# A change to a kernel

A Trainium2 kernel in raw Bass. Each change is traced through the code before it is run; then its result is given, and at the end why.

## The inputs

The reference program's inputs, by name, type and shape:

~~~text
x: float32 [8, 256, 1024]
itok_B_3_7: int32 [8]
itok_B_0_23: int32 [8]
condB_coeff: float32 [8]
itok_B_6_15: int32 [8]
mask_Bx4096x4096_ik1: int32 [8, 1024, 1024]
L0_cond_weight: float32 [8, 1024, 1024]
L1_cond_W: float32 [1024, 1024]
L1_cond_b: float32 [1024]
L1_cond_lora_As: float32 [32, 1024, 16]
L1_cond_lora_Bs: float32 [32, 16, 1024]
L2_cond_W: float32 [1024, 1024]
L2_cond_b: float32 [1024]
L3_cond_base_weight: float32 [1024, 1024]
L3_cond_base_bias: float32 [1024]
L3_cond_lora_A_w: float32 [32, 16, 1024]
L3_cond_lora_B_w: float32 [32, 1024, 16]
~~~

## The kernel

This version passes the check below. Parts that the changes do not touch are left out, as marked.

~~~python
from contextlib import ExitStack
import concourse.bass as bass
from concourse import mybir
F32 = mybir.dt.float32
F32R = mybir.dt.float32r
I32 = mybir.dt.int32
ALU = mybir.AluOpType
ACT = mybir.ActivationFunctionType
P = 128
BATCHES, TOKENS, D = 8, 256, 1024
GROUPS, HALVES, PAIR = 2, 2, 2
QUAD = HALVES * PAIR
N = PAIR * TOKENS
KT = OT = D // P
HT = KT // 2
RANK = 16
ROWS = 2 * RANK
STACK = P // ROWS
UNIT = KT * P
BLOCK = HT * 2 * N
RAW, HI, AUX = 7, 4, 2
OWN = QUAD * OT
TILES = HALVES * OT
PRODUCTS = 14
GROUP_UNITS = 2 * (OWN + PRODUCTS)
AHEAD = 2
LORA_B_FROM = (3, 11)
FIRST_UNIT = (0, OWN, OWN + PRODUCTS, 2 * OWN + PRODUCTS)
LORA_SCALE = {1: 2.0, 3: 1.0}
LORA_FROM = 10
ORDER = [("A11", 0), ("A11", 1), ("A12", 1), ("A12", 0), ("S1", 1), ("S1", 0), ("S2", 1), ("S2", 0),
         ("S3", 1), ("S3", 0), ("S4", 1), ("S4", 0), ("A22", 1), ("A22", 0)]
AT = {p: i for i, p in enumerate(ORDER)}
SOURCE = {"A11": (0, 0), "A12": (0, 1), "S1": (1, 1), "S2": (0, 0), "S3": (1, 1), "S4": (0, 1), "A22": (1, 1)}
M_ORDER = [2, 3, 0, 1]
M_AT = {m: i for i, m in enumerate(M_ORDER)}
SUMMED = [p for p in ORDER if p[0] != "A12"]
BEGUN = {"A11": (1, 1), "S1": (2, 2), "S2": (1, 2), "S3": (2, 1)}
FINISHED = [(1, 1), (2, 2), (1, 2), (2, 1)]
LORA_ORDER = [(1, 1), (1, 2), (2, 2), (2, 1)]
T_SUMS_BEFORE = {"A11": 2, "S1": 6, "S2": 6, "S3": 8}
# ... lines 42 to 44 left out
    table = {}
    for g in range(GROUPS):
        for layer in range(4):
# ... lines 48 to 60 left out
SLOTS = block_slots()
def unit(g, layer, i):
    return GROUP_UNITS * g + FIRST_UNIT[layer] + i
def shared_layer(g, layer):
    return 2 * g + layer // 2
def split_units(g, layer, i):
    if g == 0:
        return unit(g, layer, i) + 1
    return GROUP_UNITS + (0 if layer == 0 else OWN) + i + 1
def from_memory(u):
    return u >= GROUP_UNITS and any(FIRST_UNIT[l] <= u - GROUP_UNITS < FIRST_UNIT[l] + PRODUCTS for l in (1, 3))
def hi_loads(u):
    return sum(1 for v in range(u % HI, u + 1, HI) if from_memory(v))
def spills(u, ring):
    return sum(1 for v in range(u % ring, u + 1, ring)
               if any(FIRST_UNIT[l] <= v < FIRST_UNIT[l] + PRODUCTS for l in (1, 3)))
def tile_at(j, o):
    return (1 - j) * OT + o
def own_tiles(g, layer):
    return TILES * (2 * g + layer // 2)
def begun_index(name, m):
    return m if name == "A11" else HT * list(BEGUN).index(name) + M_AT[m]
def begun_at(g, layer, c, m):
    name = next(n for n in BEGUN if BEGUN[n] == c)
    return 4 * HT * shared_layer(g, layer) + begun_index(name, m) + 1
def sum_at(g, layer, c, m):
    return 4 * HT * shared_layer(g, layer) + HT * FINISHED.index(c) + M_AT[m] + 1
def build(nc, x, ids, coeff, eye, w0, w1, w2, w2_diag, w3, mask, b1, b2, b3, a1, a3, lb1, lb3, out):
    with ExitStack() as ctx:
        top = [(nc.sbuf_base + 63) // 64 * 64]
        def sb(name, shape, dt):
            at = top[0]
            top[0] += (4 * shape[1] + 63) // 64 * 64
            return nc.alloc_sbuf_tensor_at(name, shape, dt, offset=at)
        def sb_two(name, shape):
            at = top[0]
            return sb(name, shape, F32R), nc.alloc_sbuf_tensor_at(f"{name}_f32", shape, F32, offset=at)
        def sem(name):
            return ctx.enter_context(nc.semaphore(name))
# ... lines 100 to 106 left out
        lora_b, lora_b_raw = sb_two("lora_b", [P, QUAD * D])
        lora_h = sb("lora_h", [P, HALVES * N], F32R)
        one = sb("one", [P, P], F32)
        bias = sb("bias", [P, 3 * OT], F32)
        coeff_sb = sb("coeff_sb", [P, BATCHES], F32)
        ids_sb = sb("ids_sb", [1, GROUPS * 3 * QUAD], I32)
        warm = sb("warm", [P, 2], F32)
        banks = [ctx.enter_context(nc.psum_tensor(f"bank{i}", [P, N], F32)) for i in range(8)]
        kept_hi = [nc.dram_tensor(f"kept_hi{n}", [PRODUCTS, P, UNIT], F32, kind="Internal").ap() for n in range(2)]
        kept_lo = [nc.dram_tensor(f"kept_lo{n}", [PRODUCTS, P, UNIT], F32, kind="Internal").ap() for n in range(2)]
        kept_b = nc.dram_tensor("kept_b", [P, QUAD * D], F32, kind="Internal").ap()
        kept_diag = nc.dram_tensor("kept_diag", [P, OT * P], F32, kind="Internal").ap()
        ids_loaded = sem("ids_loaded")
        consts_loaded = sem("consts_loaded")
        raw_loaded = [sem(f"raw_loaded{s}") for s in range(RAW)]
        hi_loaded = [sem(f"hi_loaded{s}") for s in range(HI)]
        aux_loaded = [sem(f"aux_loaded{s}") for s in range(AUX)]
# ... lines 124 to 159 left out
        half_done = sem("half_done")
        sum_begun = sem("sum_begun")
        sum_done = sem("sum_done")
        lora_added = sem("lora_added")
        lora_a_hi = sem("lora_a_hi")
        lora_b_loaded = sem("lora_b_loaded")
        lora_b_top = sem("lora_b_top")
        lora_b_hi = sem("lora_b_hi")
        lora_b_lo = sem("lora_b_lo")
        lora_b_kept = sem("lora_b_kept")
        lora_b_ready = sem("lora_b_ready")
        lora_ready = sem("lora_ready")
        h_summed = sem("h_summed")
# ... lines 173 to 175 left out
        def part(s, k, h):
            return act[s][:, k * 2 * N:(k + 1) * 2 * N].rearrange("p (b h n) -> p b h n", b=PAIR, h=2)[:, :, h, :]
        def parts(s, k, h):
            return act[s][:, k * 2 * N:(k + 2) * 2 * N].rearrange("p (b h n) -> p b h n", b=2 * PAIR, h=2)[:, :, h, :]
        def val_tile(o, j):
            return val[:, (o * HALVES + j) * N:(o * HALVES + j + 1) * N]
        def first_tile(k, b):
            return val_tile(k, 1)[:, b * TOKENS:(b + 1) * TOKENS]
        def by_batch(ap):
            return ap.rearrange("p (b n) -> p b n", n=TOKENS)
        def val_tiles(o, j):
            return val[:, o * HALVES * N:(o + 2) * HALVES * N].rearrange("p (k j n) -> p k j n", k=2, j=HALVES)[
                :, :, j, :]
        def f32_pair(s, k):
            return act_f32[s][:, k * 2 * N:(k + 2) * 2 * N].rearrange(
                "p (b h n) -> p b h n", b=2 * PAIR, h=2)[:, :, 1, :]
        def f32_part(s, k):
            return act_f32[s][:, k * 2 * N:(k + 1) * 2 * N].rearrange("p (b h n) -> p b h n", b=PAIR, h=2)[:, :, 1, :]
        def raw_slot(u):
            return raw[:, (u % RAW) * UNIT:(u % RAW + 1) * UNIT]
        def lo_slot(u):
            return w_lo[:, (u % RAW) * UNIT:(u % RAW + 1) * UNIT]
        def hi_slot(u):
            return w_hi[:, (u % HI) * UNIT:(u % HI + 1) * UNIT]
        def aux_slot(s):
            return aux[:, s * UNIT:(s + 1) * UNIT]
        def diagonal(ap, half):
            return ap[:, half * 2 * P:half * 2 * P + HT * P + 2 * P].rearrange("p (m c) -> p m c", c=P)[:, 0:6:5, :]
        def bank_sets(layer):
            return (banks[0:4], banks[4:8]) if layer == 1 else (banks[4:8], banks[0:4])
        def own_bank(layer, t):
            return banks[(t + (4 if layer == 2 else 0)) % 8]
        @block.sync
        def _(sp):
            def pick(table, i):
                return table[bass.ds(i, 1), :, :].rearrange("a p n -> (a p) n")
            def row_of(g, kind, entries, b):
                at = (g * 3 + kind) * QUAD + b
                return sp.value_load(ids_sb[0:1, at:at + 1], min_val=0, max_val=entries - 1)
            def rows_of(g, kind, entries):
                return [row_of(g, kind, entries, b) for b in range(QUAD)]
            def slot_free(u):
                if u >= RAW:
                    sp.wait_ge(units_done, u - RAW + 1)
                    if spills(u - RAW, RAW) != (spills(u - 2 * RAW, RAW) if u >= 2 * RAW else 0):
                        sp.wait_ge(spilled_lo[u % RAW], 16 * spills(u - RAW, RAW))
            def load_unit(u, src):
                slot_free(u)
                sp.dma_start(raw_slot(u) if src.dtype == F32 else raw_slot(u).bitcast(src.dtype), src).then_inc(raw_loaded[u % RAW], 16)
            def load_lora_a(g, layer, table):
                rows = rows_of(g, 1 + layer // 2, table.shape[0])
                n = shared_layer(g, layer)
                if n:
                    sp.wait_ge(lora_ready, n)
                for b in range(QUAD):
                    sp.dma_start(lora_a_raw[:, b * KT * RANK:(b + 1) * KT * RANK], pick(table, rows[b])).then_inc(
                        lora_loaded, 16)
            def load_lora_b(g, layer, table):
                rows = rows_of(g, 1 + layer // 2, table.shape[0])
                if layer == 1:
                    sp.wait_ge(lora_b_kept, 16 * QUAD * (g + 1))
                elif g:
                    sp.wait_ge(lora_added, 4 * HT * 2 * g)
                for b in range(QUAD):
                    sp.dma_start(lora_b_raw[:, b * D:(b + 1) * D], pick(table, rows[b])).then_inc(lora_b_loaded, 16)
            def reload_lora_b(g, b):
                sp.wait_ge(lora_added, 4 * HT * (2 * g + 1))
                sp.dma_start(lora_b[:, b * D:(b + 1) * D].bitcast(F32), kept_b[:, b * D:(b + 1) * D]).then_inc(
                    lora_b_ready, 16)
            def load_own(g, i, rows):
                j, o, b = 1 - i // (OWN // 2), i % (OWN // 2) // PAIR, i % PAIR
                load_unit(unit(g, 0, i), pick(w0, rows[PAIR * j + b] * OT + o))
            def load_mask(g, i):
                j, o, b = 1 - i // (OWN // 2), i % (OWN // 2) // PAIR, i % PAIR
                load_unit(unit(g, 2, i), mask[(QUAD * g + PAIR * j + b) * OT + o, :, :])
            def load_shared(g, layer, i, w):
                name, half = ORDER[i]
                u = unit(g, layer, i)
                if g == 0:
                    if name == "S1":
                        if layer == 3:
                            sp.wait_ge(merged, OWN)
                        else:
                            sp.wait_ge(diag_kept, 16)
                        sp.dma_start(aux_slot(half), w[(2 + 0) * 2 + half, :, :]).then_inc(aux_loaded[half], 16)
                    bi, bj = SOURCE[name]
                    load_unit(u, w[(2 * bi + bj) * 2 + half, :, :])
                else:
                    slot_free(u)
                    sp.dma_start(lo_slot(u).bitcast(F32), kept_lo[layer // 2][i, :, :]).then_inc(raw_loaded[u % RAW], 16)
            def load_shared_hi(g, layer, i):
                u = unit(g, layer, i)
                sp.wait_ge(units_done, u - HI + 1)
                sp.dma_start(hi_slot(u).bitcast(F32), kept_hi[layer // 2][i, :, :]).then_inc(hi_loaded[u % HI], 16)
            def load_next(g, i, half_of_inputs, j):
                s = SLOTS[g + 1, 0][half_of_inputs, j + 1]
                sp.wait_ge(units_done, unit(g, 3, i) + 1)
                for k in range(HT):
                    o = HT * (half_of_inputs - 1) + k
                    sp.dma_start(f32_part(s, k), by_batch(x[((g + 1) * HALVES + j) * KT + o, :, :])).then_inc(
                        next_loaded[tile_at(j, o)], 16)
            sp.dma_start(ids_sb[:, :], ids).then_inc(ids_loaded, 16)
            sp.wait_ge(ids_loaded, 16)
            first_row = row_of(0, 0, w0.shape[0] // OT, PAIR)
            first_unit = pick(w0, first_row * OT)
            sp.dma_start(raw_slot(0)[:, 0:UNIT // 2], first_unit[:, 0:UNIT // 2]).then_inc(part_loaded, 16)
            sp.dma_start(raw_slot(0)[:, UNIT // 2:UNIT], first_unit[:, UNIT // 2:UNIT]).then_inc(raw_loaded[0], 16)
            load_unit(1, pick(w0, row_of(0, 0, w0.shape[0] // OT, PAIR + 1) * OT))
            for g in range(GROUPS):
                rows = rows_of(g, 0, w0.shape[0] // OT)
                for i in range(2, OWN):
                    load_own(g, i, rows)
                    if i == RAW - 2 and g == 0:
                        for o in range(OT):
                            sp.dma_start(val_tile(o, 0), x[o, :, :]).then_inc(x_loaded[o], 16)
                    if i == RAW + 2:
                        load_lora_b(g, 3, lb3)
                    if i == OWN // 2 - 4:
                        load_lora_a(g, 1, a1)
                    if i == OWN // 2 + OT:
                        load_lora_b(g, 1, lb1)
                for i in range(PRODUCTS):
                    load_shared(g, 1, i, w1)
                    if g and i >= RAW - HI:
                        load_shared_hi(g, 1, i - (RAW - HI))
                for i in range(OWN):
                    load_mask(g, i)
                    if g and i < RAW - HI:
                        load_shared_hi(g, 1, PRODUCTS - (RAW - HI) + i)
                    if i == OWN // 2 - 4:
                        load_lora_a(g, 3, a3)
                    if i % HT == 0 and OT <= i < OT + QUAD * HT:
                        reload_lora_b(g, (i - OT) // HT)
                for i in range(PRODUCTS):
                    load_shared(g, 3, i, w3)
                    if g and i >= RAW - HI:
                        load_shared_hi(g, 3, i - (RAW - HI))
                    if g + 1 < GROUPS:
                        if i == 9:
# ... lines 315 to 328 left out
            for m in M_ORDER:
                o = HT * (half - 1) + m
                sp.wait_ge(sum_done, sum_at(GROUPS - 1, 3, (half, j), m))
                sp.dma_start(out[((GROUPS - 1) * HALVES + j - 1) * OT + o, :, :], val_tile(o, j - 1)).then_inc(
                    last_stored, 16)
            sp.wait_ge(last_stored, 16 * HT)
            for t in range(TILES):
                last = t in [tile_at(0, HT + m) for m in M_ORDER]
                sp.wait_ge(stored[t], 16 * (GROUPS - 1 if last else GROUPS))
        @block.gpsimd
        def _(pool):
            def spill(layer, i):
                u = unit(0, layer, i)
                pool.wait_ge(split_ready, split_units(0, layer, i))
                pool.dma_start(kept_hi[layer // 2][i, :, :], hi_slot(u).bitcast(F32)).then_inc(spilled_hi[u % HI], 16)
                pool.dma_start(kept_lo[layer // 2][i, :, :], lo_slot(u).bitcast(F32)).then_inc(spilled_lo[u % RAW], 16)
            def load_w2(g, w):
                j, o = 1 - w // OT, w % OT
                if w >= AUX:
                    pool.wait_ge(merged, OWN * g + PAIR * (w - AUX + 1))
                else:
                    pool.wait_ge(summed_weights, len(SUMMED) * g + SUMMED.index(("S4", 0)) + 1)
                pool.dma_start(aux_slot(w % AUX)[:, 0:P], kept_diag[:, o * P:(o + 1) * P]).then_inc(
                    w2_loaded[w % AUX], 16)
                pool.dma_start(aux_slot(w % AUX)[:, P:UNIT], w2[o, :, :]).then_inc(w2_loaded[w % AUX], 16)
            def keep_lora_b(g, b):
                n = 2 * QUAD * g + b + 1
                pool.wait_ge(lora_b_top, n)
                pool.wait_ge(lora_b_lo, n)
                if g:
                    pool.wait_ge(lora_b_ready, 16 * QUAD * g)
                pool.dma_start(kept_b[:, b * D:(b + 1) * D], lora_b[:, b * D:(b + 1) * D].bitcast(F32)).then_inc(
                    lora_b_kept, 16)
            def masked_weights(g, first):
                for w in range(first, TILES):
                    load_w2(g, w)
            def store(g, c, i):
                half, j = c
                m = M_ORDER[i]
                o = HT * (half - 1) + m
                t = tile_at(j - 1, o)
                pool.wait_ge(sum_done, sum_at(g, 3, c, m))
                pool.dma_start(out[(g * HALVES + j - 1) * OT + o, :, :], val_tile(o, j - 1)).then_inc(stored[t], 16)
            def reload(g, c, i):
                half, j = c
                o = HT * (half - 1) + M_ORDER[i]
                t = tile_at(j - 1, o)
                pool.wait_ge(stored[t], 16 * (g + 1))
                pool.dma_start(val_tile(o, j - 1), x[((g + 1) * HALVES + j - 1) * KT + o, :, :]).then_inc(val_loaded[t], 16)
            for k in range(HT, KT):
                pool.dma_start(first_tile(k, 0), x[KT + k, :, 0:TOKENS]).then_inc(first_loaded[0][k], 16)
            for k in range(KT):
                pool.dma_start(first_tile(k, 1), x[KT + k, :, TOKENS:N]).then_inc(first_loaded[1][k], 16)
            pool.dma_start(one[:, :], eye).then_inc(consts_loaded, 16)
            pool.dma_start(coeff_sb[:, :], coeff).then_inc(consts_loaded, 16)
            for n, b in enumerate((b1, b2, b3)):
                pool.dma_start(bias[:, n * OT:(n + 1) * OT], b).then_inc(consts_loaded, 16)
            pool.wait_ge(units_done, 1)
            pool.dma_start(aux_slot(0), w2_diag).then_inc(diag_loaded, 16)
            pool.wait_ge(diag_plus, 1)
            pool.dma_start(kept_diag, aux_slot(0)).then_inc(diag_kept, 16)
            for b in range(QUAD):
                keep_lora_b(0, b)
            for i in range(PRODUCTS):
                if i == AT["A22", 1]:
                    pool.wait_ge(diag_kept, 16)
                    for w in range(AUX):
                        load_w2(0, w)
                spill(1, i)
            masked_weights(0, AUX)
            after = {AT["S1", 0]: (1, 1), AT["S4", 1]: (2, 2), AT["A22", 1]: (1, 2)}
            for i in range(PRODUCTS):
                spill(3, i)
                if i in after:
                    for n in range(HT):
                        store(0, after[i], n)
                if i in (AT["S2", 1], AT["A22", 1]):
                    c = after[AT["S1", 0] if i == AT["S2", 1] else AT["S4", 1]]
                    for n in range(HT):
                        reload(0, c, n)
            for n in range(HT):
                reload(0, (1, 2), n)
            for n in range(HT):
                store(0, (2, 1), n)
            for n in range(HT):
                reload(0, (2, 1), n)
            for b in range(QUAD):
                keep_lora_b(1, b)
            masked_weights(1, 0)
            for c in FINISHED[:3]:
                for n in range(HT):
                    store(1, c, n)
        @block.scalar
        def _(act_e):
            def identity(dst, src, b):
                return nc.scalar.activation(dst, src, ACT.Identity, bias=b)
            def copy(dst, src, scale=1.0):
                return nc.scalar.activation(dst, src, ACT.Copy, scale=scale)
            def hi_free(u):
                if u >= HI:
                    act_e.wait_ge(units_done, u - HI + 1)
                    if spills(u - HI, HI) != (spills(u - 2 * HI, HI) if u >= 2 * HI else 0):
                        act_e.wait_ge(spilled_hi[u % HI], 16 * spills(u - HI, HI))
            def own_weight(g, i):
                u = unit(g, 0, i)
                act_e.wait_ge(raw_loaded[u % RAW], 16 * (u // RAW + 1))
                hi_free(u)
                copy(hi_slot(u), raw_slot(u)).then_inc(hi_ready, 1)
            def shared_weight(layer, i):
                u = unit(0, layer, i)
                name, half = ORDER[i]
                if ORDER[i] in SUMMED:
                    act_e.wait_ge(summed_weights, len(SUMMED) * (layer // 2) + SUMMED.index(ORDER[i]) + 1)
                else:
                    act_e.wait_ge(raw_loaded[u % RAW], 16 * (u // RAW + 1))
                hi_free(u)
                src = aux_slot(half) if name in ("S1", "S2") else raw_slot(u)
                copy(hi_slot(u), src).then_inc(hi_ready, 1)
            def sign(g, i):
                u = unit(g, 2, i)
                act_e.wait_ge(raw_loaded[u % RAW], 16 * (u // RAW + 1))
                nc.scalar.activation(raw_slot(u), raw_slot(u).bitcast(I32), ACT.Copy,
                                     scale=2.0, bias=-1.0).then_inc(sign_ready, 1)
            def merged_weight(g, i):
                u = unit(g, 2, i)
                act_e.wait_ge(merged, OWN * g + i + 1)
                hi_free(u)
                copy(hi_slot(u), raw_slot(u)).then_inc(hi_ready, 1)
            def masked_drain(g, t):
                j, o = 1 - t // OT, t % OT
                act_e.wait_ge(units_done, unit(g, 2, 2 * t + 1) + 1)
                identity(val_tile(o, j), own_bank(2, t)[:, :],
                         bias[:, OT + o:OT + o + 1]).then_inc(own_drained, 1)
            def result_hi(g, layer, t):
                j, o = 1 - t // OT, t % OT
                act_e.wait_ge(own_drained, own_tiles(g, layer) + t + 1)
                s = SLOTS[g, layer + 1][o // HT + 1, j + 1]
                copy(part(s, o % HT, 0), by_batch(val_tile(o, j))).then_inc(own_hi, 1)
            def first_part_hi(k, b):
                act_e.wait_ge(first_loaded[b][k], 16)
                s = SLOTS[0, 0][k // HT + 1, 2]
                copy(part(s, k % HT, 0)[:, b, :], first_tile(k, b)).then_inc(first_hi, 1)
            def second_hi(o):
                act_e.wait_ge(x_loaded[o], 16)
                s = SLOTS[0, 0][o // HT + 1, 1]
                copy(part(s, o % HT, 0), by_batch(val_tile(o, 0))).then_inc(x_hi, 1)
            def next_hi(t):
                j, o = 1 - t // OT, t % OT
                act_e.wait_ge(next_loaded[t], 16)
                s = SLOTS[1, 0][o // HT + 1, j + 1]
                copy(part(s, o % HT, 0), f32_part(s, o % HT)).then_inc(x_hi, 1)
            def sum_hi(g, n):
                half, j = FINISHED[n // HT]
                m = M_ORDER[n % HT]
                act_e.wait_ge(sum_done, sum_at(g, 1, (half, j), m))
                s = SLOTS[g, 2][half, j]
                copy(part(s, m, 0), by_batch(val_tile(HT * (half - 1) + m, j - 1))).then_inc(c_hi, 1)
            def t_part_hi(g, layer, n, i):
                act_e.wait_ge(t_summed, 8 * shared_layer(g, layer) + 2 * n + i + 1)
                s = SLOTS[g, layer][f"T{n + 1}"]
                copy(parts(s, 2 * i, 0), f32_pair(s, 2 * i)).then_inc(t_hi, 1)
            def begin_sum(g, layer, name, m):
                a, b = bank_sets(layer)
                half, j = BEGUN[name]
                i = AT[name, m // 2]
                if m % 2:
                    act_e.wait_ge(units_done, unit(g, layer, i) + 1)
                else:
                    act_e.wait_ge(half_done, PRODUCTS * shared_layer(g, layer) + i + 1)
                act_e.wait_ge(t_summed, 8 * shared_layer(g, layer) + T_SUMS_BEFORE[name])
                o = HT * (half - 1) + m
                identity(val_tile(o, j - 1), (b if name == "S1" else a)[m][:, :],
                         bias[:, (layer - 1) * OT + o:(layer - 1) * OT + o + 1]).then_inc(sum_begun, 1)
            def lora_a_part(g, layer):
                n = shared_layer(g, layer)
                act_e.wait_ge(lora_loaded, 16 * QUAD * (n + 1))
                copy(lora_a[:, :].rearrange("p (k h r) -> p k h r", h=2, r=RANK)[:, :, 0, :],
                     lora_a_raw[:, :].rearrange("p (k r) -> p k r", r=RANK)).then_inc(lora_a_hi, 1)
            def lora_b_part(g, layer, b):
                n = 2 * QUAD * g + (QUAD if layer == 1 else 0) + b
                cols = slice(b * D, (b + 1) * D)
                act_e.wait_ge(lora_b_loaded, 16 * (n - b + QUAD))
                if n:
                    act_e.wait_ge(lora_b_lo, n)
                copy(lora_h[P // 2:P, :], lora_b_raw[P // 2:P, cols], LORA_SCALE[layer]).then_inc(lora_b_hi, 1)
                copy(lora_b[0:P // 2, cols], lora_b_raw[0:P // 2, cols], LORA_SCALE[layer]).then_inc(lora_b_top, 1)
            def product_hi(g, layer, j):
                n = 2 * shared_layer(g, layer) + 1 - j
                act_e.wait_ge(h_summed, n + 1)
                act_e.wait_ge(lora_b_lo, 2 * QUAD * (g + 1))
                b = bank_sets(layer)[1]
                for q in (0, 2):
                    last = copy(lora_h[q * ROWS:(q + 1) * ROWS, j * N:(j + 1) * N], b[1 - j][0:ROWS, :])
                last.then_inc(h_hi, 1)
            def own_layer(g, layer):
                for t in range(TILES):
# ... lines 525 to 539 left out
                        second_hi(t)
                    if layer == 0 and g == 1 and t < HT:
                        next_hi(TILES - HT + t)
                    if t == LORA_FROM:
                        lora_a_part(g, layer + 1)
                    if layer == 0:
                        for l, first in zip((3, 1), LORA_B_FROM):
                            if first <= t < first + QUAD:
                                lora_b_part(g, l, t - first)
                if layer == 2:
                    masked_drain(g, TILES - 1)
                result_hi(g, layer, TILES - 1)
            def next_weights(g, layer, i):
                n = i + HI - 1
                if n < PRODUCTS:
# ... lines 555 to 652 left out
        def _(dve):
            tt = nc.vector.tensor_tensor
            steps = [0]
            def step(op):
                op.then_inc(weight_step, 1)
                steps[0] += 1
                dve.wait_ge(weight_step, steps[0])
            def low(u, layer_count, src):
                dve.wait_ge(hi_ready, layer_count)
                tt(lo_slot(u), src, hi_slot(u).bitcast(F32), ALU.subtract).then_inc(split_ready, 1)
            def own_weight(g, layer, i):
                u = unit(g, layer, i)
                low(u, split_units(g, layer, i), raw_slot(u))
# ... lines 666 to 673 left out
                def with_ones(ap):
                    return tt(diagonal(ap, half), diagonal(ap, half), ones, ALU.add)
# ... lines 676 to 689 left out
            def shared_weight(layer, i):
                u = unit(0, layer, i)
                name, half = ORDER[i]
                low(u, split_units(0, layer, i),
                    aux_slot(half) if name in ("S1", "S2") else raw_slot(u))
# ... lines 695 to 704 left out
            def plus_one():
                dve.wait_ge(diag_loaded, 16)
                tiles = aux_slot(0).rearrange("p (o c) -> p o c", c=P)
                tt(tiles, tiles, one[:, :].unsqueeze(1).broadcast_to([P, OT, P]), ALU.add).then_inc(diag_plus, 1)
            def drain(g, t):
                j, o = 1 - t // OT, t % OT
                dve.wait_ge(units_done, unit(g, 0, 2 * t + 1) + 1)
                if g:
                    dve.wait_ge(val_loaded[t], 16)
                tt(val_tile(o, j), own_bank(0, t)[:, :], val_tile(o, j), ALU.add).then_inc(own_drained, 1)
            def result_lo(g, layer, t):
                j, o = 1 - t // OT, t % OT
                dve.wait_ge(own_hi, own_tiles(g, layer) + t + 1)
                s = SLOTS[g, layer + 1][o // HT + 1, j + 1]
                tt(part(s, o % HT, 1), by_batch(val_tile(o, j)), part(s, o % HT, 0).bitcast(F32),
                   ALU.subtract).then_inc(own_split, 1)
            def first_part_lo(k, b):
                dve.wait_ge(first_hi, KT * b + k + 1)
                s = SLOTS[0, 0][k // HT + 1, 2]
                tt(part(s, k % HT, 1)[:, b, :], first_tile(k, b), part(s, k % HT, 0)[:, b, :].bitcast(F32),
                   ALU.subtract).then_inc(first_split, 1)
            def second_lo(o):
                dve.wait_ge(x_hi, o + 1)
                s = SLOTS[0, 0][o // HT + 1, 1]
                tt(part(s, o % HT, 1), by_batch(val_tile(o, 0)), part(s, o % HT, 0).bitcast(F32),
                   ALU.subtract).then_inc(x_split, 1)
            def next_lo(t):
                j, o = 1 - t // OT, t % OT
                dve.wait_ge(x_hi, OT + t + 1)
                s = SLOTS[1, 0][o // HT + 1, j + 1]
                tt(part(s, o % HT, 1), f32_part(s, o % HT), part(s, o % HT, 0).bitcast(F32),
                   ALU.subtract).then_inc(x_split, 1)
            def sum_lo(g, n):
                half, j = FINISHED[n // HT]
                m = M_ORDER[n % HT]
                dve.wait_ge(c_hi, 4 * HT * g + n + 1)
                s = SLOTS[g, 2][half, j]
                tt(part(s, m, 1), by_batch(val_tile(HT * (half - 1) + m, j - 1)), part(s, m, 0).bitcast(F32),
                   ALU.subtract).then_inc(c_split, 1)
            def t_sum(g, layer, n, i):
# ... lines 745 to 748 left out
                if n in (1, 3):
                    dve.wait_ge(t_summed, 8 * shared_layer(g, layer) + 2 * (n - 1 if n == 1 else 1) + i + 1)
                dst = f32_pair(slots[f"T{n + 1}"], k).rearrange("p (k b) n -> p k b n", b=PAIR)
                def tiles(o, j):
                    return val_tiles(o, j).rearrange("p k (b n) -> p k b n", b=PAIR)
                def t(n):
                    return f32_pair(slots[f"T{n}"], k).rearrange("p (k b) n -> p k b n", b=PAIR)
                a, b = ((tiles(k, 1), tiles(k, 0)), (tiles(HT + k, 1), t(1)),
                        (tiles(HT + k, 1), tiles(k, 1)), (tiles(HT + k, 0), t(2)))[n]
                tt(dst, a, b, ALU.subtract).then_inc(t_summed, 1)
            def t_lo(g, layer, n, i):
                dve.wait_ge(t_hi, 8 * shared_layer(g, layer) + 2 * n + i + 1)
                s = SLOTS[g, layer][f"T{n + 1}"]
                tt(parts(s, 2 * i, 1), f32_pair(s, 2 * i), parts(s, 2 * i, 0).bitcast(F32),
                   ALU.subtract).then_inc(t_split, 1)
            def finish_sum(g, layer, n):
                half, j = FINISHED[n // HT]
                m = M_ORDER[n % HT]
                a, b = bank_sets(layer)
                dve.wait_ge(lora_added, 4 * HT * shared_layer(g, layer) + LORA_ORDER.index((half, j)) * HT + n % HT + 1)
                if (half, j) == (1, 2):
                    i = AT["S4", m // 2]
                    if m % 2:
                        dve.wait_ge(units_done, unit(g, layer, i) + 1)
                    else:
                        dve.wait_ge(half_done, PRODUCTS * shared_layer(g, layer) + i + 1)
                dve.wait_ge(sum_begun, begun_at(g, layer, (half, j), m))
                v = val_tile(HT * (half - 1) + m, j - 1)
                tt(v, (b if (half, j) in ((1, 1), (1, 2)) else a)[m][:, :], v, ALU.add).then_inc(sum_done, 1)
            def lora_a_part(g, layer):
                dve.wait_ge(lora_a_hi, shared_layer(g, layer) + 1)
                a = lora_a[:, :].rearrange("p (k h r) -> p k h r", h=2, r=RANK)
                tt(a[:, :, 1, :], lora_a_raw[:, :].rearrange("p (k r) -> p k r", r=RANK), a[:, :, 0, :].bitcast(F32),
                   ALU.subtract).then_inc(lora_ready, 1)
            def lora_b_part(g, layer, b):
                n = 2 * QUAD * g + (QUAD if layer == 1 else 0) + b
                cols = slice(b * D, (b + 1) * D)
                dve.wait_ge(lora_b_hi, n + 1)
                nc.vector.scalar_tensor_tensor(
                    lora_b[P // 2:P, cols], lora_b_raw[P // 2:P, cols], LORA_SCALE[layer],
                    lora_h[P // 2:P, :].bitcast(F32), ALU.mult, ALU.subtract).then_inc(lora_b_lo, 1)
            def product_lo(g, layer, j):
                n = 2 * shared_layer(g, layer) + 1 - j
                dve.wait_ge(h_hi, n + 1)
                b = bank_sets(layer)[1]
                cols = slice(j * N, (j + 1) * N)
                for q in (1, 3):
                    last = tt(lora_h[q * ROWS:(q + 1) * ROWS, cols], b[1 - j][0:ROWS, :],
                              lora_h[0:ROWS, cols].bitcast(F32), ALU.subtract)
                last.then_inc(h_ready, 1)
            def weights_ahead(layer, n):
                if n + 1 < PRODUCTS:
                    shared_sum(layer, n + 1)
                shared_weight(layer, n)
            def own_layer(g, layer):
                for t in range(TILES):
# ... lines 805 to 821 left out
                        next_lo(TILES - HT + t)
                    if layer == 0 and g == 0 and t == 2:
                        plus_one()
                    if t == LORA_FROM:
                        lora_a_part(g, layer + 1)
                    if layer == 0:
                        for l, first in zip((3, 1), LORA_B_FROM):
                            if first <= t < first + QUAD:
                                lora_b_part(g, l, t - first)
                if layer == 0:
                    drain(g, TILES - 1)
                result_lo(g, layer, TILES - 1)
            def next_weights(g, layer, i):
                n = i + HI - 1
                if n < PRODUCTS:
# ... lines 837 to 952 left out
        def _(pe):
            def three(dst, u, col, moving_hi, moving_lo, start, stop, more=False):
                lhs_hi = hi_slot(u)[:, col * P:(col + 1) * P]
                lhs_lo = lo_slot(u)[:, col * P:(col + 1) * P]
                nc.tensor.matmul(dst, lhs_hi, moving_hi, start=start, stop=False, skip_group_check=more)
                nc.tensor.matmul(dst, lhs_hi, moving_lo, start=False, stop=False, skip_group_check=more)
                return nc.tensor.matmul(dst, lhs_lo, moving_hi, start=False, stop=stop, skip_group_check=more)
            def unit_ready(g, layer, i):
                u = unit(g, layer, i)
                if from_memory(u):
                    pe.wait_ge(raw_loaded[u % RAW], 16 * (u // RAW + 1))
                    pe.wait_ge(hi_loaded[u % HI], 16 * hi_loads(u))
                else:
                    pe.wait_ge(split_ready, split_units(g, layer, i))
# ... lines 967 to 999 left out
            def product(g, layer, name, m, dst, operand, start, stop):
                i = AT[name, m // 2]
                if m % 2 == 0:
                    unit_ready(g, layer, i)
                s = SLOTS[g, layer][operand]
                for k in range(HT):
                    if name == "A11" and m == 0:
                        pe.wait_ge(own_split, own_tiles(g, layer) + OT + k + 1)
                    last = three(dst[:, :], unit(g, layer, i), m % 2 * HT + k, part(s, k, 0), part(s, k, 1),
                                 start and k == 0, stop and k == HT - 1, not start)
                last.then_inc(units_done if m % 2 else half_done, 1)
# ... lines 1011 to 1020 left out
            def low_rank_out(o, j, dst):
                for b in range(PAIR):
                    at = (PAIR * j + b) * D + o * P
                    last = nc.tensor.matmul(dst[:, b * TOKENS:(b + 1) * TOKENS], lora_b[:, at:at + P],
                                            lora_h[:, j * N + b * TOKENS:j * N + (b + 1) * TOKENS],
                                            start=False, stop=True, skip_group_check=True)
                last.then_inc(lora_added, 1)
            def shared(g, layer):
                a, b = bank_sets(layer)
                n = shared_layer(g, layer)
                drained = own_tiles(g, layer)
                def begun(name, m):
                    pe.wait_ge(sum_begun, 16 * n + begun_index(name, m) + 1)
                def finished(c, m):
                    pe.wait_ge(sum_done, sum_at(g, layer, c, m))
                for m in range(HT):
                    pe.wait_ge(own_drained, drained + OT + m + 1)
                    product(g, layer, "A11", m, a[m], (1, 1), True, True)
                pe.wait_ge(lora_ready, n + 1)
                for j in (1, 0):
                    pe.wait_ge(own_drained, drained + TILES - HT + 1 - j + 1)
                    if j == 0:
                        pe.wait_ge(own_split, drained + TILES)
                    low_rank(g, layer, j, b[1 - j])
                for m in M_ORDER:
                    if m >= 2:
                        pe.wait_ge(own_drained, drained + TILES - HT + m + 1)
                    else:
                        pe.wait_ge(h_ready, 2 * n + 2)
                    product(g, layer, "A12", m, b[m], (2, 1), True, True)
                    if m >= 3:
                        pe.wait_ge(h_ready, 2 * n + 2)
                        if layer == 1:
                            pe.wait_ge(lora_b_top, 2 * QUAD * (g + 1))
                            pe.wait_ge(lora_b_lo, 2 * QUAD * (g + 1))
                        else:
                            pe.wait_ge(lora_b_ready, 16 * QUAD * (g + 1))
                        low_rank_out(2, 0, b[2])
                        low_rank_out(3, 0, b[3])
                    elif m < 2:
                        low_rank_out(m, 0, b[m])
                pe.wait_ge(t_split, 8 * n + 2)
                for m in M_ORDER:
                    finished((1, 1), m)
                    product(g, layer, "S1", m, b[m], "T1", True, True)
                pe.wait_ge(t_split, 8 * n + 4)
                for m in M_ORDER:
                    begun("A11", m)
                    product(g, layer, "S2", m, a[m], "T2", False, True)
                pe.wait_ge(t_split, 8 * n + 6)
                for m in M_ORDER:
                    begun("S2", m)
# ... lines 1073 to 1076 left out
                for m in M_ORDER:
                    product(g, layer, "S4", m, b[m], (2, 2), False, True)
                    if m == M_ORDER[0]:
                        for later in M_ORDER:
                            begun("S3", later)
                            low_rank_out(HT + later, 1, a[later])
                pe.wait_ge(t_split, 8 * n + 8)
                for m in M_ORDER:
                    finished((2, 2), m)
# ... lines 1086 to 1092 left out
def kernel(x, itok_B_3_7, itok_B_0_23, condB_coeff, itok_B_6_15, mask_Bx4096x4096_ik1, L0_cond_weight,
# ... lines 1094 to 1099 left out
    def units(w):
        w = np.asarray(w).reshape(-1, OT, P, KT, P)
        return np.ascontiguousarray(w.transpose(0, 1, 4, 3, 2)).reshape(-1, P, UNIT)
    def blocks(w):
        w = np.asarray(w).reshape(2, 2, HT // 2, P, 2, HT, P)
        return np.ascontiguousarray(w.transpose(0, 4, 1, 6, 2, 5, 3)).reshape(-1, P, UNIT)
    def diagonal_first(w):
        w = w.reshape(-1, OT, P, KT, P)
        return np.stack([np.roll(w[:, o], -o, axis=2) for o in range(OT)], axis=1).reshape(-1, P, UNIT)
# ... lines 1109 to 1112 left out
    arrays = {
# ... lines 1114 to 1122 left out
        "mask": diagonal_first(m.transpose(0, 3, 2, 1, 4)),
        "b1": np.asarray(L1_cond_b).reshape(OT, P).T,
        "b2": np.asarray(L2_cond_b).reshape(OT, P).T,
        "b3": np.asarray(L3_cond_base_bias).reshape(OT, P).T,
        "a1": np.asarray(L1_cond_lora_As).reshape(-1, KT, P, RANK).transpose(0, 2, 1, 3).reshape(-1, P, KT * RANK),
        "a3": a3.reshape(-1, RANK, KT, P).transpose(0, 3, 2, 1).reshape(-1, P, KT * RANK),
        "lb1": np.tile(np.asarray(L1_cond_lora_Bs), (1, P // RANK, 1)),
        "lb3": np.tile(np.asarray(L3_cond_lora_B_w).transpose(0, 2, 1), (1, P // RANK, 1)),
    }
    arrays = {f"{k}_dram": np.ascontiguousarray(v) for k, v in arrays.items()}
    nc = bacc.Bacc("TRN2", target_bir_lowering=False, num_devices=1)
    args = {k[:-5]: nc.dram_tensor(k, v.shape, mybir.dt.from_np(v.dtype), kind="ExternalInput").ap()
            for k, v in arrays.items()}
    args["coeff"] = args["coeff"].broadcast_to([P, BATCHES])
    out = nc.dram_tensor("out_dram", (pairs * OT, P, N), F32, kind="ExternalOutput").ap()
# ... lines 1138 to 1142 left out
~~~

## The check

Each version is built for the chip and then run in the instruction-level simulator with its race detector on. The run must end, and the outputs must be finite and agree with the reference within bounds. A version can fail by a data race, a semaphore race, a deadlock, NaN or inf, wrong values, a read of memory that it has not written, or a refusal by the build. The simulator fills memory that was never written with NaN and refuses most reads of bytes that still belong to an earlier tile.

## Change 1, to the kernel above

~~~diff
--- before.py
+++ after.py
@@ -24,7 +24,7 @@
 PRODUCTS = 14
 GROUP_UNITS = 2 * (OWN + PRODUCTS)
 AHEAD = 2
-LORA_B_FROM = (3, 11)
+LORA_B_AT = {3: 8, 1: 9}
 FIRST_UNIT = (0, OWN, OWN + PRODUCTS, 2 * OWN + PRODUCTS)
 LORA_SCALE = {1: 2.0, 3: 1.0}
 LORA_FROM = 10
@@ -114,7 +114,7 @@
         banks = [ctx.enter_context(nc.psum_tensor(f"bank{i}", [P, N], F32)) for i in range(8)]
         kept_hi = [nc.dram_tensor(f"kept_hi{n}", [PRODUCTS, P, UNIT], F32, kind="Internal").ap() for n in range(2)]
         kept_lo = [nc.dram_tensor(f"kept_lo{n}", [PRODUCTS, P, UNIT], F32, kind="Internal").ap() for n in range(2)]
-        kept_b = nc.dram_tensor("kept_b", [P, QUAD * D], F32, kind="Internal").ap()
+        kept_b = [nc.dram_tensor(f"kept_b{n}", [2, QUAD * RANK, D], F32, kind="Internal").ap() for n in range(2)]
         kept_diag = nc.dram_tensor("kept_diag", [P, OT * P], F32, kind="Internal").ap()
         ids_loaded = sem("ids_loaded")
         consts_loaded = sem("consts_loaded")
@@ -163,7 +163,6 @@
         lora_added = sem("lora_added")
         lora_a_hi = sem("lora_a_hi")
         lora_b_loaded = sem("lora_b_loaded")
-        lora_b_top = sem("lora_b_top")
         lora_b_hi = sem("lora_b_hi")
         lora_b_lo = sem("lora_b_lo")
         lora_b_kept = sem("lora_b_kept")
@@ -191,6 +190,9 @@
                 "p (b h n) -> p b h n", b=2 * PAIR, h=2)[:, :, 1, :]
         def f32_part(s, k):
             return act_f32[s][:, k * 2 * N:(k + 1) * 2 * N].rearrange("p (b h n) -> p b h n", b=PAIR, h=2)[:, :, 1, :]
+        def factors(ap, layer, at):
+            n = 2 * at + (0 if layer == 3 else 1)
+            return ap[0:QUAD * RANK, n * D:(n + 1) * D]
         def raw_slot(u):
             return raw[:, (u % RAW) * UNIT:(u % RAW + 1) * UNIT]
         def lo_slot(u):
@@ -230,18 +232,24 @@
                 for b in range(QUAD):
                     sp.dma_start(lora_a_raw[:, b * KT * RANK:(b + 1) * KT * RANK], pick(table, rows[b])).then_inc(
                         lora_loaded, 16)
-            def load_lora_b(g, layer, table):
-                rows = rows_of(g, 1 + layer // 2, table.shape[0])
+            def load_lora_b(g):
+                if g:
+                    sp.wait_ge(lora_added, 4 * HT * 2 * g)
+                for layer, table in ((3, lb3), (1, lb1)):
+                    rows = rows_of(g, 1 + layer // 2, table.shape[0])
+                    for b in range(QUAD):
+                        sp.dma_start(factors(lora_b_raw, layer, 0)[b * RANK:(b + 1) * RANK, :],
+                                     pick(table, rows[b])).then_inc(lora_b_loaded, 16)
+            def reload_lora_b(g, layer, b):
                 if layer == 1:
-                    sp.wait_ge(lora_b_kept, 16 * QUAD * (g + 1))
-                elif g:
-                    sp.wait_ge(lora_added, 4 * HT * 2 * g)
-                for b in range(QUAD):
-                    sp.dma_start(lora_b_raw[:, b * D:(b + 1) * D], pick(table, rows[b])).then_inc(lora_b_loaded, 16)
-            def reload_lora_b(g, b):
-                sp.wait_ge(lora_added, 4 * HT * (2 * g + 1))
-                sp.dma_start(lora_b[:, b * D:(b + 1) * D].bitcast(F32), kept_b[:, b * D:(b + 1) * D]).then_inc(
-                    lora_b_ready, 16)
+                    sp.wait_ge(lora_b_kept, 2 * 2 * 16 * (g + 1))
+                else:
+                    sp.wait_ge(lora_added, 4 * HT * (2 * g + 1))
+                for h in range(2):
+                    rows = lora_b[h * P // 2:(h + 1) * P // 2, b * D:(b + 1) * D].bitcast(F32)
+                    src = kept_b[layer // 2][h, b * RANK:(b + 1) * RANK, :]
+                    sp.dma_start(rows, src.unsqueeze(0).broadcast_to([P // 2 // RANK, RANK, D])).then_inc(
+                        lora_b_ready, 16)
             def load_own(g, i, rows):
                 j, o, b = 1 - i // (OWN // 2), i % (OWN // 2) // PAIR, i % PAIR
                 load_unit(unit(g, 0, i), pick(w0, rows[PAIR * j + b] * OT + o))
@@ -289,11 +297,12 @@
                         for o in range(OT):
                             sp.dma_start(val_tile(o, 0), x[o, :, :]).then_inc(x_loaded[o], 16)
                     if i == RAW + 2:
-                        load_lora_b(g, 3, lb3)
+                        load_lora_b(g)
                     if i == OWN // 2 - 4:
                         load_lora_a(g, 1, a1)
-                    if i == OWN // 2 + OT:
-                        load_lora_b(g, 1, lb1)
+                    if i == OWN - 2:
+                        for b in range(QUAD):
+                            reload_lora_b(g, 1, b)
                 for i in range(PRODUCTS):
                     load_shared(g, 1, i, w1)
                     if g and i >= RAW - HI:
@@ -305,7 +314,7 @@
                     if i == OWN // 2 - 4:
                         load_lora_a(g, 3, a3)
                     if i % HT == 0 and OT <= i < OT + QUAD * HT:
-                        reload_lora_b(g, (i - OT) // HT)
+                        reload_lora_b(g, 3, (i - OT) // HT)
                 for i in range(PRODUCTS):
                     load_shared(g, 3, i, w3)
                     if g and i >= RAW - HI:
@@ -351,14 +360,12 @@
                 pool.dma_start(aux_slot(w % AUX)[:, 0:P], kept_diag[:, o * P:(o + 1) * P]).then_inc(
                     w2_loaded[w % AUX], 16)
                 pool.dma_start(aux_slot(w % AUX)[:, P:UNIT], w2[o, :, :]).then_inc(w2_loaded[w % AUX], 16)
-            def keep_lora_b(g, b):
-                n = 2 * QUAD * g + b + 1
-                pool.wait_ge(lora_b_top, n)
-                pool.wait_ge(lora_b_lo, n)
-                if g:
-                    pool.wait_ge(lora_b_ready, 16 * QUAD * g)
-                pool.dma_start(kept_b[:, b * D:(b + 1) * D], lora_b[:, b * D:(b + 1) * D].bitcast(F32)).then_inc(
-                    lora_b_kept, 16)
+            def keep_lora_b(g):
+                for n, layer in enumerate((3, 1)):
+                    pool.wait_ge(lora_b_lo, 2 * g + n + 1)
+                    for h in range(2):
+                        pool.dma_start(kept_b[layer // 2][h, :, :], factors(lora_b_raw, layer, 1 - h)).then_inc(
+                            lora_b_kept, 16)
             def masked_weights(g, first):
                 for w in range(first, TILES):
                     load_w2(g, w)
@@ -387,8 +394,7 @@
             pool.dma_start(aux_slot(0), w2_diag).then_inc(diag_loaded, 16)
             pool.wait_ge(diag_plus, 1)
             pool.dma_start(kept_diag, aux_slot(0)).then_inc(diag_kept, 16)
-            for b in range(QUAD):
-                keep_lora_b(0, b)
+            keep_lora_b(0)
             for i in range(PRODUCTS):
                 if i == AT["A22", 1]:
                     pool.wait_ge(diag_kept, 16)
@@ -396,24 +402,25 @@
                         load_w2(0, w)
                 spill(1, i)
             masked_weights(0, AUX)
-            after = {AT["S1", 0]: (1, 1), AT["S4", 1]: (2, 2), AT["A22", 1]: (1, 2)}
             for i in range(PRODUCTS):
                 spill(3, i)
-                if i in after:
+                if i == AT["S1", 0]:
                     for n in range(HT):
-                        store(0, after[i], n)
-                if i in (AT["S2", 1], AT["A22", 1]):
-                    c = after[AT["S1", 0] if i == AT["S2", 1] else AT["S4", 1]]
+                        store(0, (1, 1), n)
+                if i == AT["S2", 1]:
                     for n in range(HT):
-                        reload(0, c, n)
-            for n in range(HT):
-                reload(0, (1, 2), n)
+                        reload(0, (1, 1), n)
+            for c in FINISHED[1:3]:
+                for n in range(HT):
+                    store(0, c, n)
+            for c in FINISHED[1:3]:
+                for n in range(HT):
+                    reload(0, c, n)
             for n in range(HT):
                 store(0, (2, 1), n)
             for n in range(HT):
                 reload(0, (2, 1), n)
-            for b in range(QUAD):
-                keep_lora_b(1, b)
+            keep_lora_b(1)
             masked_weights(1, 0)
             for c in FINISHED[:3]:
                 for n in range(HT):
@@ -504,18 +511,12 @@
                 act_e.wait_ge(lora_loaded, 16 * QUAD * (n + 1))
                 copy(lora_a[:, :].rearrange("p (k h r) -> p k h r", h=2, r=RANK)[:, :, 0, :],
                      lora_a_raw[:, :].rearrange("p (k r) -> p k r", r=RANK)).then_inc(lora_a_hi, 1)
-            def lora_b_part(g, layer, b):
-                n = 2 * QUAD * g + (QUAD if layer == 1 else 0) + b
-                cols = slice(b * D, (b + 1) * D)
-                act_e.wait_ge(lora_b_loaded, 16 * (n - b + QUAD))
-                if n:
-                    act_e.wait_ge(lora_b_lo, n)
-                copy(lora_h[P // 2:P, :], lora_b_raw[P // 2:P, cols], LORA_SCALE[layer]).then_inc(lora_b_hi, 1)
-                copy(lora_b[0:P // 2, cols], lora_b_raw[0:P // 2, cols], LORA_SCALE[layer]).then_inc(lora_b_top, 1)
+            def lora_b_part(g, layer):
+                act_e.wait_ge(lora_b_loaded, 2 * QUAD * 16 * (g + 1))
+                copy(factors(lora_b, layer, 1), factors(lora_b_raw, layer, 0), LORA_SCALE[layer]).then_inc(lora_b_hi, 1)
             def product_hi(g, layer, j):
                 n = 2 * shared_layer(g, layer) + 1 - j
                 act_e.wait_ge(h_summed, n + 1)
-                act_e.wait_ge(lora_b_lo, 2 * QUAD * (g + 1))
                 b = bank_sets(layer)[1]
                 for q in (0, 2):
                     last = copy(lora_h[q * ROWS:(q + 1) * ROWS, j * N:(j + 1) * N], b[1 - j][0:ROWS, :])
@@ -543,9 +544,9 @@
                     if t == LORA_FROM:
                         lora_a_part(g, layer + 1)
                     if layer == 0:
-                        for l, first in zip((3, 1), LORA_B_FROM):
-                            if first <= t < first + QUAD:
-                                lora_b_part(g, l, t - first)
+                        for l in (3, 1):
+                            if t == LORA_B_AT[l]:
+                                lora_b_part(g, l)
                 if layer == 2:
                     masked_drain(g, TILES - 1)
                 result_hi(g, layer, TILES - 1)
@@ -780,13 +781,11 @@
                 a = lora_a[:, :].rearrange("p (k h r) -> p k h r", h=2, r=RANK)
                 tt(a[:, :, 1, :], lora_a_raw[:, :].rearrange("p (k r) -> p k r", r=RANK), a[:, :, 0, :].bitcast(F32),
                    ALU.subtract).then_inc(lora_ready, 1)
-            def lora_b_part(g, layer, b):
-                n = 2 * QUAD * g + (QUAD if layer == 1 else 0) + b
-                cols = slice(b * D, (b + 1) * D)
-                dve.wait_ge(lora_b_hi, n + 1)
+            def lora_b_part(g, layer):
+                dve.wait_ge(lora_b_hi, 2 * g + (1 if layer == 3 else 2))
                 nc.vector.scalar_tensor_tensor(
-                    lora_b[P // 2:P, cols], lora_b_raw[P // 2:P, cols], LORA_SCALE[layer],
-                    lora_h[P // 2:P, :].bitcast(F32), ALU.mult, ALU.subtract).then_inc(lora_b_lo, 1)
+                    factors(lora_b, layer, 0), factors(lora_b_raw, layer, 0), LORA_SCALE[layer],
+                    factors(lora_b, layer, 1).bitcast(F32), ALU.mult, ALU.subtract).then_inc(lora_b_lo, 1)
             def product_lo(g, layer, j):
                 n = 2 * shared_layer(g, layer) + 1 - j
                 dve.wait_ge(h_hi, n + 1)
@@ -825,9 +824,9 @@
                     if t == LORA_FROM:
                         lora_a_part(g, layer + 1)
                     if layer == 0:
-                        for l, first in zip((3, 1), LORA_B_FROM):
-                            if first <= t < first + QUAD:
-                                lora_b_part(g, l, t - first)
+                        for l in (3, 1):
+                            if t == LORA_B_AT[l]:
+                                lora_b_part(g, l)
                 if layer == 0:
                     drain(g, TILES - 1)
                 result_lo(g, layer, TILES - 1)
@@ -1050,11 +1049,7 @@
                     product(g, layer, "A12", m, b[m], (2, 1), True, True)
                     if m >= 3:
                         pe.wait_ge(h_ready, 2 * n + 2)
-                        if layer == 1:
-                            pe.wait_ge(lora_b_top, 2 * QUAD * (g + 1))
-                            pe.wait_ge(lora_b_lo, 2 * QUAD * (g + 1))
-                        else:
-                            pe.wait_ge(lora_b_ready, 16 * QUAD * (g + 1))
+                        pe.wait_ge(lora_b_ready, 2 * 16 * QUAD * (n + 1))
                         low_rank_out(2, 0, b[2])
                         low_rank_out(3, 0, b[3])
                     elif m < 2:
@@ -1126,8 +1121,8 @@
         "b3": np.asarray(L3_cond_base_bias).reshape(OT, P).T,
         "a1": np.asarray(L1_cond_lora_As).reshape(-1, KT, P, RANK).transpose(0, 2, 1, 3).reshape(-1, P, KT * RANK),
         "a3": a3.reshape(-1, RANK, KT, P).transpose(0, 3, 2, 1).reshape(-1, P, KT * RANK),
-        "lb1": np.tile(np.asarray(L1_cond_lora_Bs), (1, P // RANK, 1)),
-        "lb3": np.tile(np.asarray(L3_cond_lora_B_w).transpose(0, 2, 1), (1, P // RANK, 1)),
+        "lb1": np.asarray(L1_cond_lora_Bs),
+        "lb3": np.asarray(L3_cond_lora_B_w).transpose(0, 2, 1),
     }
     arrays = {f"{k}_dram": np.ascontiguousarray(v) for k, v in arrays.items()}
     nc = bacc.Bacc("TRN2", target_bir_lowering=False, num_devices=1)
~~~

### Trace

1. Hunks in order.
 - `LORA_B_FROM` becomes `LORA_B_AT = {3: 8, 1: 9}`.
 - `kept_b` becomes two DRAM tensors of [2, 64, 1024].
 - Semaphore `lora_b_top` is removed.
 - `factors` is new: a 64-partition view of one 1024-column block.
 - SP: `load_lora_b(g)` loads both layers untiled; `reload_lora_b(g, layer, b)` broadcasts 16 rows to 64 partitions.
 - SP call sites: i = 9 loads, i = 30 reloads layer 1, and mask i = 8, 12, 16, 20 reload layer 3.
 - Pool: `keep_lora_b(g)` does four stores; the layer 3 stores and reloads of `out`/`val` are reordered.
 - ScalarE and VectorE: `lora_b_part(g, layer)` runs once per layer; `product_hi` loses a wait.
 - PE: one wait on `lora_b_ready` for both layers.
 - Host: `lb1` and `lb3` lose their 8-fold tiling.

2. Layout. `lora_b, lora_b_raw = sb_two(...)` gives two names for one address range, so `factors` blocks must be checked as bytes. With n = 2*at + (0 for layer 3, 1 for layer 1), raw occupies block 0 (layer 3) and block 1 (layer 1). The hi outputs occupy blocks 2 and 3. The lo outputs go to blocks 0 and 1, in place over raw. Four blocks of 1024 columns fill exactly 4096 columns on partitions 0..63.

3. Does the in-place lo destroy raw before hi has read it? ScalarE does `copy(factors(lora_b, layer, 1), factors(lora_b_raw, layer, 0), ...).then_inc(lora_b_hi, 1)`. VectorE waits `2 * g + (1 if layer == 3 else 2)`: 1 and 2 for g = 0, 3 and 4 for g = 1. ScalarE runs layer 3 at t = 8 and layer 1 at t = 9, so each value names the right copy. The VectorE output range equals its in0 range exactly. The Trainium skill limits the partial-overlap hazard to single-source ops in 2-port modes, and this op has two tensor inputs. Both inputs start at partition 0, so the quadrant hang does not arise.

4. Load counts. For each group eight DMAs of 16 give 128; ScalarE waits `2 * QUAD * 16 * (g + 1)` = 128, then 256. Group 1 loads sit behind `lora_added` >= 32. `low_rank_out` runs 16 times per shared layer, so 32 means both layers of group 0 are finished. No group 1 increment can meet the 128 wait early. The pieces `[b * RANK:(b + 1) * RANK]` cover partitions 0..63, and `pick` of the untiled table is [16, 1024], which matches.

5. Keep. Pool waits `lora_b_lo` 1, 2 (g = 0) and 3, 4 (g = 1). It stores `factors(lora_b_raw, layer, 1 - h)`: h = 0 takes at = 1, the hi; h = 1 takes at = 0, the lo. The removed `lora_b_top` wait ordered ScalarE's hi; now hi precedes `lora_b_hi`, which VectorE awaits before `lora_b_lo`, so the chain covers it. Also removed is the wait on `lora_b_ready` that kept group 1 from overwriting `kept_b` under a group 0 reload. The remaining chain is PE wait of 256 on `lora_b_ready`, `lora_added` 32, SP load, `lora_b_loaded` 256, hi, lo 3. That closes the DRAM reuse.

6. Reload. Layer 1 waits `lora_b_kept` >= 2*2*16*(g+1) = 64, then 128; four stores per group give exactly that. All raw, hi and lo reads are over by then, so overwriting 128 partitions is safe. In group 1 the older matmul reads were already passed by SP at its 32 wait. Layer 3 waits `lora_added` 16, then 48, which is the end of that group's layer 1 products. Partitions 0..63 receive four copies of hi and 64..127 four copies of lo: the contents that the tiled tables used to give. `kept_b[layer // 2]` is index 0 for layer 1 and 1 for layer 3 on both sides.

7. PE wait. Each reload set is 4*2 DMAs = 128 on `lora_b_ready`. The wait `2 * 16 * QUAD * (n + 1)` is 128, 256, 384, 512 for n = 0..3. Set n+1 is gated by `lora_added` or by the next group's chain, both later than PE's wait for set n, so no early meeting exists.

8. Is the broadcast DMA legal? The destination is `lora_b[h * P // 2:(h + 1) * P // 2, ...]`, [64, 1024], dim 0 stepping one partition. The source is `src.unsqueeze(0).broadcast_to([P // 2 // RANK, RANK, D])`, [4, 16, 1024]. Element counts agree at 65,536, and source order 4 then 16 matches partitions in order. The Trainium skill allows a DMA source to repeat; its warning about later dims stepping partitions concerns an SBUF pattern written that way, and the printed destination is two-dimensional. Whether the builder demands equal ranks, or how it splits the destination, is not settled by any printed line. It stays the open risk; there is no printed evidence of a refusal.

9. Removed `product_hi` wait on `lora_b_lo`. It protected `lora_h[P // 2:P, :]` as scratch for the old hi. The new hi lives in `lora_b`, so that use is gone. Could `product_hi` overwrite `lora_h` under older matmuls? In group 1, ScalarE has passed `lora_b_loaded` 256, which follows `lora_added` 32. In layer 3, `h_summed` follows low-rank products that PE issues after layer 1's output products; the skill states matmuls complete in program order. The lines that increment `h_summed` are left out, but the removed wait gave layer 3 nothing it had not already met in layer 1.

10. Can SP at i = 30 block for ever? Group 0: loading unit 30 needs `units_done` >= 24, so own tiles through t = 11 are finished, past t = 9. Pool's earlier waits are `units_done` 1, `diag_plus` (t = 2) and then `lora_b_lo`; unit 31 is needed by none of them. Group 1: Pool reaches `keep_lora_b(1)` after its group 0 work only, and the load at i = 9 was issued long before. The ScalarE and VectorE own-layer bodies are partly left out, but ScalarE's printed `lora_b_part` calls wait only on that load, and VectorE's only on ScalarE's `lora_b_hi`.

11. Pool reorder. Stores for (2,2) and (1,2) move after the final layer 3 spill; spills await `split_ready` and not a store. `FINISHED[1:3]` is (2,2), (1,2); each reload awaits `stored[t]` >= 16. Group 1 drains at t = 0..7 need these tiles, and (1,2) is tiles 0..3. Nothing printed in group 0 layer 3 waits on `val_loaded`, so postponing them costs only time.

12. F32R operands. Layer 1 matmuls now read `lora_b` bytes delivered by a DMA bitcast to F32, the form layer 3 already used; values were rounded by F32R writes before being kept. PE's first read after m = 3 follows the 128 wait, and all 128 partitions are written by then.

13. Weighing. Counts, aliasing and DRAM reuse all close. The riskiest new access is the reload over the aliased `lora_b`, closed by `lora_b_kept` at 64 per group and `lora_b_ready` at 128 per layer. The residual doubt is the rank mismatch in step 8. The forecast is a pass.

Verdict before the run: it passes the check (chance of passing: 77 in 100).

### Result

The version read memory that it had not written, or went out of bounds.

~~~text
RuntimeError: Attempt to read data for sbuf tensor lora_b_f32_69 (id: 26) accessed memory that's potentially conflicting with
  - lora_b_68 (line 94, 
~~~

## Trying a fix

The message refuses a read through `lora_b_f32`, the F32 name that `sb_two` gives to the bytes of `lora_b`, because they conflict with `lora_b`; it is cut after "line 94". `lora_b_part` makes ScalarE write hi through `lora_b` into blocks 2 and 3, and VectorE write lo through `lora_b` into blocks 0 and 1. After `lora_b_lo`, `keep_lora_b` stores both from `factors(lora_b_raw, layer, 1 - h)`, so all four stores read bytes through a name that does not own them. The waits are right; the name is wrong. The replaced store read `lora_b[...].bitcast(F32)`. The repair is to read through the writing tensor and keep the F32 dtype. Both engines' other `lora_b_raw` reads take blocks 0 and 1 before lo replaces them, so only the store line needs mending.

~~~diff
--- before.py
+++ after.py
@@ -365,5 +365,5 @@
                     pool.wait_ge(lora_b_lo, 2 * g + n + 1)
                     for h in range(2):
-                        pool.dma_start(kept_b[layer // 2][h, :, :], factors(lora_b_raw, layer, 1 - h)).then_inc(
+                        pool.dma_start(kept_b[layer // 2][h, :, :], factors(lora_b, layer, 1 - h).bitcast(F32)).then_inc(
                             lora_b_kept, 16)
             def masked_weights(g, first):
~~~

All four stores in each group now read through `lora_b`, which wrote both hi and lo, with the same bytes, shape and F32 dtype as before. No count, wait or space total moves. VectorE already uses `factors(lora_b, ...).bitcast(F32)`, so the form builds. What remains is a fault hidden behind the first: the three-dimensional broadcast source of `reload_lora_b` has built but its values are unproven, and group 1 reuses the aliased bytes. The counts recounted there close, so a pass is likely. Chance of passing: 88 in 100.

The patched version passed the check.

The pass confirms that the name in the store was what the check refused, and that the broadcast reload builds and gives values within bounds; the patched version was not run on a chip. The patch quiets the check: address, bytes and waits are those of the failing version. It gives up no overlap and no part of the change, and the printed lines show no other place to mend.

## Why change 1 failed

The rule is the check's own: the simulator refuses most reads of bytes that still belong to an earlier tile, and two tensors at one offset count as two. The old `keep_lora_b` was protected because it read `lora_b[:, b * D:(b + 1) * D].bitcast(F32)`, the name its writers used. By the code, the failing DMA would address the same bytes after the same waits, so only the checker objects; a chip was not run.

The trace in hindsight. Step 5 went wrong. It quoted `factors(lora_b_raw, layer, 1 - h)`, found the right blocks and the right wait, and closed on ordering alone. The byte layout of step 2 holds, but neither step asked under which name the bytes were last written.

The diff showed it: the removed line read `lora_b[...]` with `.bitcast(F32)`, and the added one reads `lora_b_raw`.

Step 12 checked the matmul's name and the reload DMA's bitcast but not the store's. Step 13 closed the aliased buffer on semaphore counts, and kept its residual doubt for the broadcast DMA of step 8. The patched version contains that same DMA and passes, so the builder accepts it.

The counts recomputed in steps 4, 6 and 7 hold: 128 and 256 for the loads, 64 per group for the stores, 128 per layer for the reloads.

To carry over. When a change moves or adds a read or a write of two tensors allocated at one offset, check for each read which name last wrote those bytes, as well as the address and the semaphore that orders it.
